# A change to a kernel

A Trainium2 kernel in Tile. Each change is traced through the code before it is run; then its result is given, and at the end why.

## The inputs

From the reference program:

~~~python
kernel_name = 'mk_seq_preln_d1_jaxref_r8_28c167'
~~~

The reference program's inputs, by name, type and shape:

~~~text
L0_attn_hidden_states: float32 [4, 1024, 256]
L0_attn_in_proj_w: float32 [768, 256]
L0_attn_dt_proj_w: float32 [256, 128]
L0_attn_dt_proj_b: float32 [256]
L0_attn_A_log: float32 [256, 32]
L0_attn_D_param: float32 [256]
L0_attn_out_proj_w: float32 [256, 256]
L0_attn_gate_w: float32 [704, 256]
L0_attn_up_w: float32 [704, 256]
L0_attn_down_w: float32 [256, 704]
L0_attn_norm1_w: float32 [256]
L0_attn_norm2_w: float32 [256]
L0_ffn_W1: float32 [1024, 256]
L0_ffn_W2: float32 [256, 1024]
L0_ffn_W3: float32 [1024, 256]
~~~

## The kernel

This version passes the check below.

~~~python
from collections import defaultdict
from contextlib import ExitStack
from functools import partial
import concourse.bass as bass
import concourse.tile as tile
from concourse import mybir
from concourse._compat import with_exitstack
F32 = mybir.dt.float32
AF = mybir.ActivationFunctionType
ALU = mybir.AluOpType
PSUM = bass.MemoryType.PSUM
DRAM = bass.MemoryType.DRAM
P = 128
BATCH, SEQ, DM = 4, 1024, 256
DFF = 704
HID = 1024
T = 512
TT = T // P
EPS = 1e-5
CZ, CXB, CC, CDT = 0, 256, 384, 640
@with_exitstack
def tile_block(ctx: ExitStack, tc: tile.TileContext, a, out):
    nc = tc.nc
    wp = ctx.enter_context(tc.tile_pool(name="w", bufs=1))
    p1 = ctx.enter_context(tc.tile_pool(name="p1", bufs=1))
    p2 = ctx.enter_context(tc.tile_pool(name="p2", bufs=2))
    p3 = ctx.enter_context(tc.tile_pool(name="p3", bufs=3))
    pda = ctx.enter_context(tc.tile_pool(name="pda", bufs=4))
    pub = ctx.enter_context(tc.tile_pool(name="pub", bufs=6))
    sm = ctx.enter_context(tc.tile_pool(name="sm", bufs=4))
    dr = ctx.enter_context(tc.tile_pool(name="dr", bufs=2, space=DRAM))
    ps_b = ctx.enter_context(tc.tile_pool(name="ps_b", bufs=1, space=PSUM))
    ps_x = ctx.enter_context(tc.tile_pool(name="ps_x", bufs=1, space=PSUM))
    ps_y = ctx.enter_context(tc.tile_pool(name="ps_y", bufs=1, space=PSUM))
    ps_m = ctx.enter_context(tc.tile_pool(name="ps_m", bufs=4, space=PSUM))
    ctx.enter_context(tc.manual_schedule())
    def dense_psum():
        return ps_m.tile([P, T], F32, tag="dense", name="dense")
    def load(name, shape, src, queue=nc.sync):
        t = wp.tile(shape, F32, tag=name, name=name)
        queue.dma_start(out=t, in_=src)
        return t
    def load_x(u):
        u["x"] = p3.tile([P, TT, DM], F32, tag="x", name="x")
        b, c = u["b"], u["c"]
        nc.sync.dma_start(
            out=u["x"], in_=a["x"][b, c * T : (c + 1) * T, :].rearrange("(t p) d -> p t d", p=P)
        )
    us = [{"b": b, "c": c} for b in range(BATCH) for c in range(SEQ // T)]
    load_x(us[0])
    n1 = load("n1", [P, 2], a["n1"])
    ident = load("ident", [P, P], a["ident"])
    win = load("win", [P, 2, 768], a["win"].rearrange("(k p) f -> p k f", p=P))
    dtw = load("dtw", [P, DM], a["dtw"])
    dtb = load("dtb", [P, 2], a["dtb"])
    nega = load("nega", [P, 64], a["alog"])
    esel = p3.tile([P, 4, P], F32, tag="si", name="esel")
    nc.sync.dma_start(out=esel, in_=a["esel"])
    n2 = load("n2", [P, 2], a["n2"])
    dpar = load("dpar", [P, 2], a["dpar"])
    rsel = load("rsel", [P, 8, 32], a["rsel"])
    mhalf = wp.tile([P, TT], F32, tag="mhalf", name="mhalf")
    nc.vector.memset(mhalf, -0.5)
    w2h = wp.tile([P, 8, DM], F32, tag="w2h", name="w2h")
    W = {}
    def load_k(name, cols, queue=nc.sync):
        W[name] = load(name, [P, 2, cols], a[name].rearrange("(k p) f -> p k f", p=P), queue)
    def load_wd():
        wd = W["wd"] = wp.tile([P, 6, DM], F32, tag="wd", name="wd")
        nc.sync.dma_start(
            out=wd[:, 0:5, :], in_=a["wd"][0:640, :].rearrange("(k p) f -> p k f", p=P)
        )
        nc.sync.dma_start(out=wd[0:64, 5, :], in_=a["wd"][640:DFF, :])
    def load_first():
        big = W["big"] = p1.tile([P, 8, T], F32, tag="big", name="w2big")
        nc.scalar.dma_start(out=big[:, :, 0:DM], in_=a["w2"].rearrange("(k p) f -> p k f", p=P))
        load_k("wg", 768, nc.scalar)
        load_k("wu", 640, nc.scalar)
        load_k("wo", DM, nc.scalar)
    def load_had():
        W["had"] = load("had", [P, P], a["had"])
    load_x(us[1])
    def wake_pe():
        p = dense_psum()
        for _ in range(3):
            nc.tensor.matmul(p, lhsT=ident, rhs=us[0]["x"][:, 0:2, :], start=True, stop=True)
    def scale_win(lo, hi):
        for k in range(2):
            w = win[:, k, lo:hi]
            nc.vector.tensor_scalar(w, w, n1[:, k : k + 1], None, ALU.mult)
    def scale_k(name, k):
        w = W[name][:, k, :]
        nc.scalar.activation(w, w, AF.Identity, scale=n2[:, k : k + 1])
    def hadamard(step):
        big = W["big"]
        src, dst = big[:, :, 0:DM], big[:, :, DM:T]
        if step % 2:
            src, dst = dst, src
        h = 1 << step
        for lo in range(8):
            if lo & h:
                continue
            nc.gpsimd.tensor_tensor(dst[:, lo, :], src[:, lo, :], src[:, lo + h, :], ALU.add)
            nc.gpsimd.tensor_tensor(dst[:, lo + h, :], src[:, lo, :], src[:, lo + h, :], ALU.subtract)
    def hadamard_end(k):
        pw = dense_psum().rearrange("p (k d) -> p k d", k=2)
        for j in range(2):
            nc.tensor.matmul(
                pw[:, j, :], lhsT=W["had"], rhs=W["big"][:, k + j, DM:T], start=True, stop=True
            )
        nc.scalar.mul(w2h[:, k : k + 2, :], pw, 1.0 / 32.0)
    def row_stats(u, src, ts, centred=True):
        if 0 in ts:
            u["mv"] = sm.tile([P, 2, TT], F32, tag="mv", name="mv")
        for t in ts:
            junk = p1.tile([P, DM], F32, tag="junk", name="junk")
            nm, ms = u["mv"][:, 0, t : t + 1], u["mv"][:, 1, t : t + 1]
            if centred:
                nc.scalar.activation(
                    junk, src[:, t, :], AF.Identity, scale=-1.0 / (16 * DM), accum_out=nm
                )
            nc.scalar.activation(
                junk,
                src[:, t, :],
                AF.Square,
                bias=nm if centred else 0.0,
                scale=1.0 / 16,
                accum_out=ms,
            )
    def row_stats_first(u, src):
        u["mv"] = sm.tile([P, 2, TT], F32, tag="mv", name="mv")
        st = sm.tile([P, TT, 6], F32, tag="st", name="st")
        ag = sm.tile([P, TT, 2], F32, tag="ag", name="ag")
        for t in range(TT):
            nc.vector.bn_stats(st[:, t, :], src[:, t, :])
        for t in range(TT):
            nc.vector.bn_aggr(ag[:, t, :], st[:, t, :])
        nc.vector.tensor_copy(u["mv"][:, 1, :], ag[:, :, 1])
        nc.vector.tensor_scalar(u["mv"][:, 0, :], ag[:, :, 0], -1.0 / 16, None, ALU.mult)
    def rsqrt_eps(dst, var):
        nc.gpsimd.tensor_scalar(dst, var, EPS, 1.0, ALU.add, ALU.mult)
        nc.gpsimd.tensor_tensor(dst, dst, mhalf, ALU.pow)
    def scaled_rows(dst, src, scale, bias, ts):
        for t in ts:
            nc.scalar.activation(
                dst[:, t, :],
                src[:, t, :],
                AF.Identity,
                bias=bias[:, t : t + 1] if bias is not None else 0.0,
                scale=scale[:, t : t + 1],
            )
    def transposes(u, src):
        u["pt"] = [dense_psum() for _ in range(2)]
        for k in range(2):
            for t in range(TT):
                nc.tensor.transpose(
                    u["pt"][k][:, t * P : (t + 1) * P], src[:, t, k * P : (k + 1) * P], ident
                )
    def transposed(u, name, copies=(nc.scalar.copy, nc.scalar.copy)):
        u[name] = p3.tile([P, 2, T], F32, tag="T", name=name)
        for k in range(2):
            copies[k](u[name][:, k, :], u["pt"][k])
    def project(w, col, n, src, dst=None):
        if dst is None:
            dst = dense_psum()
        for k in range(2):
            nc.tensor.matmul(
                dst[:n],
                lhsT=w[:, k, col : col + n],
                rhs=src[:, k, :],
                start=(k == 0),
                stop=(k == 1),
            )
        return dst
    todo = defaultdict(lambda: defaultdict(list))
    def at(tick, lane, fn, *args):
        todo[tick][lane].append(partial(fn, *args))
    def run(tick, lane):
        for fn in todo[tick].pop(lane, ()):
            fn()
    def gated(tick, u, dst, wa, wb, chunks, src, z=None):
        g = [{} for _ in chunks]
        pe_z, act_z = z[0]["z"] if z else (None, None)
        def pe(i, name, w):
            c, n = chunks[i]
            if n < P:
                both = project(W[w], c * P, 2 * n, u[src])
                g[i]["pg"], g[i]["pu"] = both, both[n:]
            else:
                g[i][name] = project(W[w], c * P, n, u[src])
        def silus():
            for i, (_, n) in enumerate(chunks):
                g[i]["si"] = p3.tile([P, T], F32, tag="si", name="si")
                nc.scalar.activation(g[i]["si"][:n], g[i]["pg"][:n], AF.Silu)
            if z:
                act_z(z[1])
        def up(i):
            n = chunks[i][1]
            g[i]["up"] = p3.tile([P, T], F32, tag="up", name="up")
            nc.scalar.copy(g[i]["up"][:n], g[i]["pu"][:n])
        def product(i):
            c, n = chunks[i]
            nc.gpsimd.tensor_tensor(u[dst][:n, c, :], g[i]["si"][:n], g[i]["up"][:n], ALU.mult)
        three = len(chunks) == 3
        steps = [(i, *s) for s in (("pg", wa), ("pu", wb)) for i in range(len(chunks))]
        steps = [s for s in steps if chunks[s[0]][1] == P or s[1] == "pg"]
        late = z and len(steps) == 6
        steps = [(pe, *s) for s in steps]
        if z:
            steps.insert(3, (pe_z, z[1]))
        for k, step in enumerate(steps):
            at(tick + k // 2, "PE", *step)
        at(tick + 1, "ACTend" if three else "ACT", silus)
        at(tick + 2, "ACT", up, 0)
        for i in range(1, len(chunks)):
            if i == 2 and late:
                at(tick + 3, "ACT", up, i)
            else:
                at(tick + 2, "ACTend", up, i)
        at(tick + 2, "POOL", product, 0)
        for i in range(1, len(chunks)):
            at(tick + 3, "POOL", product, i)
    def add_rows(tick, u, lhs, rhs, per_tick, lane="PE"):
        po = {}
        def pe(t):
            if t % 2 == 0:
                po[t // 2] = dense_psum().rearrange("p (t d) -> p t d", t=2)
            left, right = lhs(), rhs()
            n = len(left)
            for k in range(n):
                nc.tensor.matmul(
                    po[t // 2][:, t % 2, :],
                    lhsT=left[k][:, t * P : (t + 1) * P],
                    rhs=right[k],
                    start=(k == 0),
                    stop=(k == n - 1),
                )
        def add(i):
            hr = u["hr"][:, 2 * i : 2 * i + 2, :]
            nc.vector.tensor_tensor(hr, hr, po[i], ALU.add)
        for t in range(TT):
            at(tick + t // per_tick, lane, pe, t)
            if t % 2:
                at(tick + t // per_tick + 1, "DVE", add, t // 2)
    def pre(u, H):
        s = {}
        def small():
            s["small"] = t = sm.tile([P, 4, TT], F32, tag="s", name="s")
            rr, nmr = t[:, 0, :], t[:, 1, :]
            nc.gpsimd.tensor_scalar(rr, u["mv"][:, 1, :], 1.0 + EPS, EPS * EPS, ALU.mult, ALU.add)
            nc.gpsimd.tensor_tensor(rr, rr, mhalf, ALU.pow)
            nc.gpsimd.tensor_tensor(nmr, u["mv"][:, 0, :], rr, ALU.mult)
            nc.gpsimd.tensor_scalar(nmr, nmr, 16.0, None, ALU.mult)
            s["rr"], s["nmr"] = rr, nmr
        def small_end():
            r1, nm1 = (s["small"][:, i, :] for i in (2, 3))
            rsqrt_eps(r1, u["mv"][:, 1, :])
            nc.gpsimd.tensor_tensor(nm1, u["mv"][:, 0, :], r1, ALU.mult)
            nc.gpsimd.tensor_scalar(nm1, nm1, 16.0, None, ALU.mult)
            u["r1"], u["nm1"] = r1, nm1
        def un(ts):
            if 0 in ts:
                s["un"] = p1.tile([P, TT, DM], F32, tag="tok", name="un")
            scaled_rows(s["un"], u["x"], s["rr"], s["nmr"], ts)
        def un_dve(ts):
            for t in ts:
                nc.vector.tensor_scalar(
                    s["un"][:, t, :],
                    u["x"][:, t, :],
                    s["rr"][:, t : t + 1],
                    s["nmr"][:, t : t + 1],
                    ALU.mult,
                    ALU.add,
                )
        def pe_x():
            s["px"] = project(win, CXB, P, u["ut"])
            s["pr"] = project(win, CDT, P, u["ut"])
        def act_x():
            s["xb"] = p2.tile([P, T], F32, tag="tmp", name="xb")
            nc.scalar.copy(s["xb"], s["px"])
            s["raw"] = p2.tile([P, T], F32, tag="tmp", name="raw")
            nc.scalar.copy(s["raw"], s["pr"])
        def dma_xb():
            u["xbd"] = dr.tile([P, T], F32, tag="xbd", name="xbd")
            nc.sync.dma_start(out=u["xbd"], in_=s["xb"])
        def dma_xr(kv):
            if kv == 0:
                u["xr"] = p2.tile([P, 2, T], F32, tag="xr", name="xr")
            for b in range(4):
                rows = u["xbd"][32 * kv + 8 * b : 32 * kv + 8 * b + 8, :]
                nc.sync.dma_start(
                    out=u["xr"][32 * b : 32 * b + 32, kv, :],
                    in_=rows.unsqueeze(0).broadcast_to([4, 8, T]),
                )
        def pe_dt(hs=(0, 1)):
            if 0 in hs:
                s["pv"] = {}
            for h in hs:
                s["pv"][h] = dense_psum()
                nc.tensor.matmul(
                    s["pv"][h], lhsT=dtw[:, h * P : (h + 1) * P], rhs=s["raw"], start=True, stop=True
                )
        def act_dt(h):
            if h == 0:
                s["dt"] = [p2.tile([P, T], F32, tag="dt", name="dt") for _ in range(2)]
                u["dtd"] = dr.tile([2, 32, 4, T], F32, tag="dtd", name="dtd")
                u["ud"] = dr.tile([2, 32, 4, T], F32, tag="ud", name="ud")
            nc.scalar.activation(s["dt"][h], s["pv"][h], AF.Softplus, bias=dtb[:, h : h + 1])
        def dma_dt(h):
            nc.sync.dma_start(out=u["dtd"][h].rearrange("m b t -> b m t"), in_=s["dt"][h])
        def make_u(h, eng):
            s["du"] = p1.tile([P, T], F32, tag="du", name="du")
            eng.tensor_tensor(s["du"], s["dt"][h], u["xr"][:, h, :], ALU.mult)
        def dma_u(h):
            nc.sync.dma_start(out=u["ud"][h].rearrange("m b t -> b m t"), in_=s["du"])
        def pe_c(h):
            s["pc"] = project(win, CC + h * P, P, u["ut"])
        def act_c(h):
            if h == 0:
                u["cd"] = dr.tile([2, P, T], F32, tag="cd", name="cd")
            s["cc", h] = p2.tile([P, T], F32, tag="tmp", name="cc")
            nc.scalar.copy(s["cc", h], s["pc"])
        def dma_c(h):
            nc.sync.dma_start(out=u["cd"][h], in_=s["cc", h])
        def pe_z(h):
            s["pz", h] = project(win, CZ + h * P, P, u["ut"])
        def act_z(h):
            if h == 0:
                u["zs"] = p2.tile([P, 2, T], F32, tag="zs", name="zs")
            nc.scalar.activation(u["zs"][:, h, :], s["pz", h], AF.Silu)
        u["z"] = pe_z, act_z
        def pe_raw():
            s["pr"] = project(win, CDT, P, u["ut"])
        def act_raw():
            s["raw"] = p2.tile([P, T], F32, tag="tmp", name="raw")
            nc.scalar.copy(s["raw"], s["pr"])
        def pe_xb():
            s["px"] = project(win, CXB, P, u["ut"])
        def act_xb():
            s["xb"] = p2.tile([P, T], F32, tag="tmp", name="xb")
            nc.scalar.copy(s["xb"], s["px"])
        def widen():
            wx = p3.tile([P, T], F32, tag="up", name="wx")
            s["wx"] = wx.rearrange("p (k f) -> p k f", k=2)
            for k in range(2):
                nc.gpsimd.tensor_copy(
                    s["wx"][:, k, 0:P].rearrange("p (b j i) -> p b j i", b=4, j=4),
                    win[:, k, CXB : CXB + 32]
                    .rearrange("p (b i) -> p b i", b=4)
                    .unsqueeze(2)
                    .broadcast_to([P, 4, 4, 8]),
                )
                nc.gpsimd.tensor_copy(
                    s["wx"][:, k, P : 2 * P].rearrange("p (n q) -> p n q", q=4),
                    win[:, k, CXB + 64 : CXB + 96].unsqueeze(2).broadcast_to([P, 32, 4]),
                )
        def pe_xr():
            s["pxr"] = project(s["wx"], 0, P, u["ut"])
        def pe_br():
            u["pb"] = ps_b.tile([P, T], F32, tag="b", name="pb")
            project(s["wx"], P, P, u["ut"], u["pb"])
        def copy_xr():
            u["xr"] = p2.tile([P, 2, T], F32, tag="xr", name="xr")
            nc.vector.tensor_copy(u["xr"][:, 0, :], s["pxr"])
        def copy_br():
            u["br", 0] = p1.tile([P, T], F32, tag="br", name="br")
            nc.vector.tensor_copy(u["br", 0], u["pb"])
        def u_first():
            s["du"] = p1.tile([P, T], F32, tag="du", name="du")
            nc.vector.tensor_tensor(s["du"], s["dt"][0], s["pxr"], ALU.mult)
        def spread_first(b, name, src):
            p = u[name, b] = dense_psum()
            rhs = s["dt"][0] if src == "dt" else s["du"]
            nc.tensor.matmul(p, lhsT=esel[:, b, :], rhs=rhs, start=True, stop=True)
        if H == 0:
            at(-20, "DVE", row_stats_first, u, u["x"])
            at(-18, "ACT", un, (0, 1))
            at(-18, "DVE", un_dve, (2, 3))
            at(-18, "DVE", scale_win, CDT, CDT + P)
            at(-18, "DVE", scale_win, CXB, CXB + P)
            at(-19, "POOL", small)
            at(-18, "POOL", widen)
            at(-18, "POOL", small_end)
            at(-17, "PE", lambda: transposes(u, s["un"]))
            at(-17, "ACTend", transposed, u, "ut", (nc.scalar.copy, nc.vector.tensor_copy))
            at(-16, "PE", pe_raw)
            at(-16, "PE", pe_xr)
            at(-16, "DVE", scale_win, CZ, CXB)
            at(-16, "DVE", scale_win, CC, CDT)
            at(-15, "ACT", act_raw)
            at(-14, "PE", pe_dt, (0,))
            at(-14, "PE", pe_br)
            at(-13, "ACT", act_dt, 0)
            at(-13, "DVE", u_first)
            at(-13, "SP", dma_dt, 0)
            at(-13, "SP", dma_u, 0)
            for b in (0, 1):
                at(-12, "PE", spread_first, b, "pdt", "dt")
                at(-12, "PE", spread_first, b, "pu", "du")
            at(-13, "DVE", copy_xr)
            at(-13, "DVE", copy_br)
            at(-2, "PEend", pe_c, 0)
            at(-2, "ACTend", act_c, 0)
            at(-1, "SP", dma_c, 0)
            at(-2, "PEend", spread_first, 2, "pdt", "dt")
            at(-2, "PEend", spread_first, 3, "pdt", "dt")
            at(-2, "PEend", spread_first, 2, "pu", "du")
            at(-1, "PE", spread_first, 3, "pu", "du")
            at(0, "PE", pe_xb)
            at(0, "PE", pe_dt, (1,))
            at(1, "ACT", act_xb)
            at(1, "ACTend", act_dt, 1)
            at(2, "PE", pe_c, 1)
            at(2, "SP", dma_xb)
            at(3, "PE", pe_z, 0)
            at(3, "ACT", act_c, 1)
            at(4, "PE", pe_z, 1)
            at(4, "ACTend", act_z, 0)
            at(4, "ACTend", act_z, 1)
            at(3, "SPend", dma_dt, 1)
            at(3, "SPend", dma_xr, 1)
            at(5, "SPend", dma_c, 1)
            at(7, "POOL", make_u, 1, nc.gpsimd)
            at(9, "SPend", dma_u, 1)
            return
        if H == 32:
            at(0, "ACTend", lambda: row_stats(u, u["x"], (0, 1)))
            at(1, "ACTend", lambda: row_stats(u, u["x"], (2, 3)))
            at(3, "POOL", small)
            at(5, "POOL", small_end)
            at(4, "ACT", un, (0, 1))
            at(5, "ACT", un, (2, 3))
            at(6, "PE", lambda: transposes(u, s["un"]))
            at(6, "ACTend", transposed, u, "ut")
        else:
            at(H - 54, "SP", load_x, u)
            at(H - 45, "ACTend", lambda: row_stats(u, u["x"], (0, 1)))
            at(H - 43, "ACTend", lambda: row_stats(u, u["x"], (2, 3)))
            at(H - 39, "POOL", small)
            at(H - 37, "POOL", small_end)
            at(H - 32, "ACT", un, (0, 1))
            at(H - 31, "ACT", un, (2, 3))
            at(H - 30, "PE", lambda: transposes(u, s["un"]))
            at(H - 30, "ACTend", transposed, u, "ut")
        at(H - 24, "PE", pe_x)
        at(H - 23, "ACT", act_x)
        at(H - 22, "SP", dma_xb)
        at(H - 19, "SPend", dma_xr, 0)
        at(H - 17, "SPend", dma_xr, 1)
        at(H - 16, "PE", pe_dt)
        at(H - 16, "PE", pe_c, 0)
        if H == 32:
            for h in range(2):
                at(H - 11, "PE", pe_z, h)
                at(H - 11, "ACTend", act_z, h)
        at(H - 15, "ACT", act_dt, 0)
        at(H - 15, "ACT", act_dt, 1)
        at(H - 14, "ACT", act_c, 0)
        at(H - 13, "POOL", make_u, 0, nc.gpsimd)
        at(H - 13, "SPend", dma_dt, 0)
        at(H - 11, "SPend", dma_c, 0)
        at(H - 11, "SPend", dma_u, 0)
        at(H - 10, "PE", pe_c, 1)
        at(H - 9, "ACT", act_c, 1)
        at(H - 1, "SPend", dma_c, 1)
        at(H + 5, "SPend", dma_dt, 1)
        at(H + 5, "POOL", make_u, 1, nc.gpsimd)
        at(H + 7, "SPend", dma_u, 1)
    def post(u, E, other):
        s = {}
        def hr(ts):
            if 0 in ts:
                u["hr"] = p2.tile([P, TT, DM], F32, tag="hr", name="hr")
            scaled_rows(u["hr"], u["x"], u["r1"], u["nm1"], ts)
        def small2():
            t = sm.tile([P, 2, TT], F32, tag="s2", name="s2")
            r3 = t[:, 1, :]
            rsqrt_eps(r3, u["mv"][:, 1, :])
            s["r3"] = r3
        def small3():
            t = sm.tile([P, 2, TT], F32, tag="s2", name="s2")
            nm, r4 = t[:, 0, :], t[:, 1, :]
            nm16, var = u["mv"][:, 0, :], u["mv"][:, 1, :]
            rsqrt_eps(r4, var)
            nc.gpsimd.tensor_tensor(nm, nm16, r4, ALU.mult)
            nc.gpsimd.tensor_scalar(nm, nm, 16.0, None, ALU.mult)
            s["r4"], s["nm"] = r4, nm
        def hn(scale, bias):
            s["tok"] = p1.tile([P, TT, DM], F32, tag="tok", name="hn")
            scaled_rows(s["tok"], u["hr"], s[scale], s[bias] if bias else None, range(TT))
        def big(name):
            u[name] = p1.tile([P, 8, T], F32, tag="big", name=name)
        def store():
            b, c = u["b"], u["c"]
            nc.sync.dma_start(
                out=out[b, c * T : (c + 1) * T, :].rearrange("(t p) d -> p t d", p=P), in_=u["hr"]
            )
        at(E + 3, "ACT", hr, (0, 1))
        at(E + 4, "ACT", hr, (2, 3))
        add_rows(
            E + 3,
            u,
            lambda: [u["yt"][:, k, :] for k in range(2)],
            lambda: [W["wo"][:, k, :] for k in range(2)],
            4,
            "PEend",
        )
        at(E + 5, "ACTend", lambda: row_stats(u, u["hr"], (0, 1), False))
        at(E + 6, "ACTend", lambda: row_stats(u, u["hr"], (2, 3), False))
        at(E + 7, "POOL", small2)
        at(E + 8, "ACT", hn, "r3", None)
        at(E + 9, "PE", lambda: transposes(u, s["tok"]))
        at(E + 9, "ACTend", transposed, u, "ht")
        at(E + 9, "POOL", lambda: nc.gpsimd.tensor_tensor(u["hr"], u["hr"], u["x"], ALU.add))
        at(E + 10, "PE", big, "m")
        sizes = [min(P, DFF - c * P) for c in range(6)]
        chunks = list(enumerate(sizes))
        for i in range(2):
            gated(E + 10 + 3 * i, u, "m", "wg", "wu", chunks[3 * i : 3 * i + 3], "ht",
                  (other, i) if other else None)
        add_rows(
            E + 18,
            u,
            lambda: [u["m"][:n, c, :] for c, n in enumerate(sizes)],
            lambda: [W["wd"][:n, c, :] for c, n in enumerate(sizes)],
            1,
        )
        at(E + 20, "ACTend", lambda: row_stats(u, u["hr"], (0, 1)))
        at(E + 22, "ACTend", lambda: row_stats(u, u["hr"], (2, 3)))
        at(E + 23, "POOL", small3)
        at(E + 24, "ACT", hn, "r4", "nm")
        at(E + 25, "PE", lambda: transposes(u, s["tok"]))
        at(E + 25, "ACTend", transposed, u, "xt")
        at(E + 26, "PE", big, "g")
        chunks8 = [(c, P) for c in range(8)]
        for i in range(3):
            gated(E + 26 + 3 * i, u, "g", "w1", "w3", chunks8[3 * i : 3 * i + 3], "xt")
        add_rows(
            E + 36,
            u,
            lambda: [u["g"][:, c, :] for c in range(8)],
            lambda: [w2h[:, c, :] for c in range(8)],
            1,
        )
        at(E + 43, "SPend", store)
    an = nega.rearrange("p (h j b a) -> p h j b a", h=2, j=4, b=4)
    NQ = 16 * len(us)
    qs = [
        {"u": us[q // 16], "h": q // 8 % 2, "j": q // 2 % 4, "g": q % 2, "n": q % 16}
        for q in range(NQ)
    ]
    def spread(s, dst, src, b0=0, n=4):
        m = 8 * s["j"] + 4 * s["g"]
        rows = s["u"][src][s["h"], m : m + 4, b0 : b0 + n].rearrange("q b t -> q (b t)")
        nc.sync.dma_start(
            out=dst.rearrange("p b t -> p (b t)"),
            in_=rows.unsqueeze(0).broadcast_to([32, 4, n * T]),
        )
    def dma_da(q):
        s = qs[q]
        s["da"] = pda.tile([P, 4, T], F32, tag="da", name="da")
        spread(s, s["da"], "dtd")
    def dma_ub(q, half):
        s = qs[q]
        s["ub", half] = pub.tile([P, 2, T], F32, tag="ub", name="ub")
        spread(s, s["ub", half], "ud", 2 * half, 2)
    def dma_br(q):
        u, h = qs[q]["u"], qs[q]["h"]
        u["br", h] = p1.tile([P, T], F32, tag="br", name="br")
        nc.sync.dma_start(
            out=u["br", h],
            in_=u["xbd"][64 + 32 * h : 96 + 32 * h, :].unsqueeze(1).broadcast_to([32, 4, T]),
        )
    def dma_cr(q):
        s = qs[q]
        if s["g"]:
            s["cr"] = qs[q - 1]["cr"]
            return
        s["cr"] = p2.tile([P, T], F32, tag="cr", name="cr")
        src = s["u"]["cd"][s["h"], 32 * s["j"] : 32 * s["j"] + 32, :]
        nc.sync.dma_start(out=s["cr"], in_=src.unsqueeze(1).broadcast_to([32, 4, T]))
    def exp(q, b):
        s = qs[q]
        if q == 0 and b == 0:
            s["da"] = pda.tile([P, 4, T], F32, tag="da", name="da")
        da = s["da"][:, b, :]
        nc.scalar.activation(
            da,
            da if q else s["u"]["pdt", b],
            AF.Exp,
            scale=an[:, s["h"], s["j"], b, s["g"] : s["g"] + 1],
        )
    def carry_of(s):
        return s["u"]["carry"][:, s["h"], s["j"], :, s["g"]]
    def copy_b(q):
        u, h = qs[q]["u"], qs[q]["h"]
        u["pb"] = ps_b.tile([P, T], F32, tag="b", name="pb")
        nc.scalar.copy(u["pb"], u["br", h])
    def times_b(q, b0):
        s = qs[q]
        u = s["u"]
        if q == 0:
            s["bx"] = ps_x.tile([P, 2, T], F32, tag="bx", name="bx")
            for i in range(2):
                nc.vector.tensor_tensor(s["bx"][:, i, :], u["pu", b0 + i], u["br", 0], ALU.mult)
            return
        s["bx"] = ps_x.tile([P, 2, T], F32, tag="bx", name="bx")
        nc.vector.tensor_tensor(
            s["bx"], s["ub", b0 // 2], u["pb"].unsqueeze(1).broadcast_to([P, 2, T]), ALU.mult
        )
    def scan(q, b):
        s = qs[q]
        u = s["u"]
        da = s["da"][:, b, :]
        start = 0.0 if u["c"] == 0 else carry_of(s)[:, b : b + 1]
        nc.vector.tensor_tensor_scan(da, da, s["bx"][:, b % 2, :], start, ALU.mult, ALU.add)
    def times_c(q):
        s = qs[q]
        u = s["u"]
        if u["c"] == 0:
            if s["n"] == 0:
                kept = p2.tile([P, 2, 4, 4, 2], F32, tag="carry", name="carry")
                u["carry"] = us[us.index(u) + 1]["carry"] = kept
            nc.gpsimd.tensor_copy(carry_of(s), s["da"][:, :, T - 1])
        nc.gpsimd.tensor_tensor(
            s["da"], s["da"], s["cr"].unsqueeze(1).broadcast_to([P, 4, T]), ALU.mult
        )
    def sum_states(q):
        s = qs[q]
        u = s["u"]
        first, last = s["n"] % 8 == 0, s["n"] % 8 == 7
        if first:
            u["py"] = ps_y.tile([P, T], F32, tag="y", name="py")
        for b in range(4):
            nc.tensor.matmul(
                u["py"][32 * b : 32 * b + 32, :],
                lhsT=rsel[:, 2 * s["j"] + s["g"], :],
                rhs=s["da"][:, b, :],
                start=first,
                stop=last,
            )
        if last:
            at(2 * q + 4, "DVE", y_dx, u, s["h"])
            at(2 * q + 5, "POOL0", y_z, u, s["h"])
    def y_dx(u, h):
        if h == 0:
            u["yt"] = p3.tile([P, 2, T], F32, tag="T", name="yt")
        nc.vector.scalar_tensor_tensor(
            u["yt"][:, h, :], u["xr"][:, h, :], dpar[:, h : h + 1], u["py"], ALU.mult, ALU.add
        )
    def y_z(u, h):
        nc.gpsimd.tensor_tensor(u["yt"][:, h, :], u["yt"][:, h, :], u["zs"][:, h, :], ALU.mult)
    for k, u in enumerate(us):
        pre(u, 32 * k)
    for k, u in enumerate(us):
        post(u, 32 * k + 32, us[k + 2] if k + 2 < len(us) else None)
    def weights_ready():
        nc.scalar.activation(nega, nega, AF.Exp)
        nc.vector.tensor_scalar(nega, nega, -1.0, None, ALU.mult)
    at(-20, "PE", wake_pe)
    at(-18, "ACTend", load_first)
    at(-17, "ACTend", weights_ready)
    at(-2, "DVE", times_b, 0, 0)
    at(-2, "SP", dma_da, 1)
    at(-1, "SPend", dma_cr, 0)
    at(-1, "SPend", dma_cr, 1)
    loads = [
        (5, load_had),
        (9, load_wd),
        (15, load_k, "w1", HID),
        (21, load_k, "w3", HID),
    ]
    for t, *f in loads:
        at(t, "SPend", *f)
    for k in range(2):
        at(13 + k, "ACTend", scale_k, "wg", k)
        at(15 + k, "ACTend", scale_k, "wu", k)
    for i in range(3):
        at(-16 + i, "POOL", hadamard, i)
    for i in range(4):
        at(10 + i, "PE", hadamard_end, 2 * i)
    for q in range(8, NQ, 8):
        at(2 * q - 8, "SPend", dma_br, q)
        at(2 * q - 1, "ACTb", copy_b, q)
    def has(q):
        return 0 <= q < NQ
    tick = min(todo)
    while todo:
        q, half = divmod(tick, 2)
        run(tick, "PE")
        run(tick, "ACT")
        if has(q) and tick:
            times_b(q, 2 * half)
        run(tick, "ACTb")
        if has(q + 1):
            for b in (2 * half, 2 * half + 1):
                exp(q + 1, b)
        if has(q):
            scan(q, 2 * half)
        run(tick, "DVE")
        if has(q):
            scan(q, 2 * half + 1)
        run(tick, "POOL0")
        if half == 0 and has(q - 1):
            times_c(q - 1)
        run(tick, "POOL")
        if half == 1 and has(q - 1):
            sum_states(q - 1)
        run(tick, "PEend")
        run(tick, "ACTend")
        run(tick, "SP")
        for x in range(2, 6) if tick == -1 else (tick + 6,):
            if tick >= -1 and has(x // 2):
                dma_ub(*divmod(x, 2))
        if half == 1 and q >= -1:
            if has(q + 3):
                dma_da(q + 3)
            if has(q + 2) and q >= 0:
                dma_cr(q + 2)
        run(tick, "SPend")
        assert not todo[tick], (tick, list(todo[tick]))
        del todo[tick]
        tick += 1
def _laid_out(i):
    import numpy as np
    b, j, r = np.meshgrid(np.arange(4), np.arange(4), np.arange(8), indexing="ij")
    half = (32 * j + 8 * b + r).reshape(-1)
    order = np.concatenate([half, P + half])
    def cols(v):
        return v.reshape(2, P).T
    rsel = np.zeros((32, 4, 8, 32), np.float32)
    for m in range(8):
        for q in range(4):
            rsel[:, q, m, 4 * m + q] = 1.0
    esel = np.zeros((P, 4, 32, 4), np.float32)
    for k in range(4):
        for q in range(4):
            esel[32 * k + q, k, :, q] = 1.0
    esel = esel.reshape(P, 4, P)
    had = np.ones((1, 1), np.float32)
    while had.shape[0] < P:
        had = np.block([[had, had], [had, -had]])
    w = {k.split("_", 2)[2]: v for k, v in i.items()}
    win = w["in_proj_w"].T
    laid = {
        "x": w["hidden_states"],
        "win": np.concatenate([win[:, order], win[:, 256:]], axis=1),
        "dtw": w["dt_proj_w"].T[:, order],
        "dtb": cols(w["dt_proj_b"][order]),
        "alog": w["A_log"].reshape(64, 4, 32).transpose(2, 1, 0).reshape(P, 64),
        "dpar": cols(w["D_param"][order]),
        "wo": w["out_proj_w"].T[order],
        "wg": np.concatenate([w["gate_w"].T, w["up_w"].T[:, 640:]], axis=1),
        "wu": w["up_w"].T[:, :640],
        "wd": w["down_w"].T,
        "n1": cols(w["norm1_w"]),
        "n2": cols(w["norm2_w"]),
        "w1": w["W1"].T,
        "w2": w["W2"].T,
        "w3": w["W3"].T,
        "ident": np.eye(P, dtype=np.float32),
        "rsel": rsel.reshape(P, 8, 32),
        "had": had.astype(np.float32),
        "esel": esel,
    }
    return {k: np.ascontiguousarray(v) for k, v in laid.items()}
def kernel(**inputs):
    import concourse.bacc as bacc
    import numpy as np
    from concourse.bass_utils import run_bass_kernel_spmd
    laid = _laid_out({k: np.asarray(v) for k, v in inputs.items()})
    nc = bacc.Bacc("TRN2", target_bir_lowering=False, num_devices=1)
    aps = {
        k: nc.dram_tensor(f"in_{k}", v.shape, mybir.dt.from_np(v.dtype), kind="ExternalInput").ap()
        for k, v in laid.items()
    }
    out = nc.dram_tensor("out_0", (BATCH, SEQ, DM), F32, kind="ExternalOutput").ap()
    with tile.TileContext(nc) as tc:
        tile_block(tc, aps, out)
    r = run_bass_kernel_spmd(nc, [{f"in_{k}": v for k, v in laid.items()}], core_ids=[0])
    return r.results[0]["out_0"]
~~~

## The check

Each version is built for the chip and then run in the instruction-level simulator with its race detector on. The run must end, and the outputs must be finite and agree with the reference within bounds. A version can fail by a data race, a semaphore race, a deadlock, NaN or inf, wrong values, a read of memory that it has not written, or a refusal by the build. The simulator fills memory that was never written with NaN and refuses most reads of bytes that still belong to an earlier tile. Tile gives a tile its slot at its first write; tiles of one tag take their slots in the order in which the code first writes them, while other ready work may be reordered; a deadlock over slots is found when the kernel is built. The race detector takes semaphore waits and drains, with what follows from them, as order. Queue order serves between TensorE's matmuls and transposes, except in the row-tile case below; on another engine it does not order a compute instruction's write after an earlier compute instruction's read, whatever the distance. It also counts as data races, when nothing orders them, two engines on one PSUM bank and 32-partition quadrant, reads included; two matmuls from different row tiles of one tiling mode into one bank and quadrant; and two Pool instructions in which different Q7 cores both read or both write the same 16 partitions, the cores being counted from each operand's start partition. A wait on an engine's compute instruction covers its earlier compute instructions. Most reads of SBUF or PSUM bytes last written under another tensor's name are refused, padding included.

## Change 1, to the kernel above

~~~diff
--- before.py
+++ after.py
@@ -220,7 +220,7 @@
         at(tick + 2, "POOL", product, 0)
         for i in range(1, len(chunks)):
             at(tick + 3, "POOL", product, i)
-    def add_rows(tick, u, lhs, rhs, per_tick, lane="PE"):
+    def add_rows(tick, u, lhs, rhs, per_tick, lane="PE", on_pool=False):
         po = {}
         def pe(t):
             if t % 2 == 0:
@@ -238,10 +238,22 @@
         def add(i):
             hr = u["hr"][:, 2 * i : 2 * i + 2, :]
             nc.vector.tensor_tensor(hr, hr, po[i], ALU.add)
+        def evict(i):
+            ev = p3.tile([P, T], F32, tag="up", name="ev")
+            po[i] = ev.rearrange("p (t d) -> p t d", t=2), po[i]
+            nc.scalar.copy(*po[i])
+        def add_pool(i):
+            hr = u["hr"][:, 2 * i : 2 * i + 2, :]
+            nc.gpsimd.tensor_tensor(hr, hr, po[i][0], ALU.add)
         for t in range(TT):
             at(tick + t // per_tick, lane, pe, t)
             if t % 2:
-                at(tick + t // per_tick + 1, "DVE", add, t // 2)
+                after = tick + t // per_tick + 1
+                if on_pool:
+                    at(after, "ACTend", evict, t // 2)
+                    at(after + 1, "POOL", add_pool, t // 2)
+                else:
+                    at(after, "DVE", add, t // 2)
     def pre(u, H):
         s = {}
         def small():
@@ -516,7 +528,7 @@
         sizes = [min(P, DFF - c * P) for c in range(6)]
         chunks = list(enumerate(sizes))
         for i in range(2):
-            gated(E + 10 + 3 * i, u, "m", "wg", "wu", chunks[3 * i : 3 * i + 3], "ht",
+            gated(E + 10 + 4 * i, u, "m", "wg", "wu", chunks[3 * i : 3 * i + 3], "ht",
                   (other, i) if other else None)
         add_rows(
             E + 18,
@@ -541,6 +553,7 @@
             lambda: [u["g"][:, c, :] for c in range(8)],
             lambda: [w2h[:, c, :] for c in range(8)],
             1,
+            on_pool=u is not us[-1],
         )
         at(E + 43, "SPend", store)
     an = nega.rearrange("p (h j b a) -> p h j b a", h=2, j=4, b=4)
@@ -612,8 +625,14 @@
         s = qs[q]
         u = s["u"]
         da = s["da"][:, b, :]
-        start = 0.0 if u["c"] == 0 else carry_of(s)[:, b : b + 1]
+        start = float(u["c"])
         nc.vector.tensor_tensor_scan(da, da, s["bx"][:, b % 2, :], start, ALU.mult, ALU.add)
+    def start_from(q, half):
+        s = qs[q]
+        if s["u"]["c"]:
+            two = slice(2 * half, 2 * half + 2)
+            first = s["da"][:, two, 0]
+            nc.gpsimd.tensor_tensor(first, first, carry_of(s)[:, two], ALU.mult)
     def times_c(q):
         s = qs[q]
         u = s["u"]
@@ -691,6 +710,8 @@
         run(tick, "ACT")
         if has(q) and tick:
             times_b(q, 2 * half)
+            if half:
+                start_from(q, 1)
         run(tick, "ACTb")
         if has(q + 1):
             for b in (2 * half, 2 * half + 1):
@@ -704,6 +725,8 @@
         if half == 0 and has(q - 1):
             times_c(q - 1)
         run(tick, "POOL")
+        if half == 1 and has(q + 1):
+            start_from(q + 1, 0)
         if half == 1 and has(q - 1):
             sum_states(q - 1)
         run(tick, "PEend")
~~~

### Trace

**Step 1. The diff, hunk by hunk.**
- `add_rows` gains `on_pool`.
- New `evict` writes a `p3` tile of tag `up` (3 slots) from a `dense` PSUM tile. New `add_pool` adds it into `hr` on Pool. They sit at `ACTend` of `after` and `POOL` of `after + 1`.
- `gated` for the second batch of `m` chunks moves from `E + 13` to `E + 14`. It touches `dense` (4 PSUM slots), `si`, `up` and `m`.
- The last `add_rows` of every unit but the last uses `on_pool`.
- `scan` starts from 0.0 or 1.0. `start_from` multiplies column 0 of `da` by the carry on Pool.
- Two calls to `start_from` are added in the tick loop.

**Step 2. `start_from`: is the arithmetic the same?** The scan computes `state = da * state + bx`. For `c == 1` the first step was `da0 * carry + bx0`. It is now `(da0 * carry) * 1.0 + bx0`, the same value. For `c == 0` the function returns without work and the start is 0.0. Both agree with the old code.

**Step 3. `start_from`: is it placed between `exp` and `scan`?**
- Take q = 16 (unit 1, c = 1). At tick 30 (q = 15, half 0) `exp(16, 0)` and `exp(16, 1)` are issued; at tick 31 `exp(16, 2)` and `exp(16, 3)`.
- Later in tick 31 `start_from(16, 0)` covers b = 0, 1. Their scans are in tick 32.
- In tick 33 `start_from(16, 1)` covers b = 2, 3, before `scan(16, 2)` in that tick.
- The carry element for n = 0 was written by `times_c(0)` at tick 2. At the end, q = 127, `start_from(127, 0)` comes in tick 253 and `start_from(127, 1)` in tick 255.
- Shapes are [P, 2] against [P, 2], both SBUF and F32, so Pool may do it. The accesses go through tile names, so Tile adds the semaphores between ACT, Pool and DVE.

**Step 4. `evict` and `add_pool`: slots and legality.** For unit k with E = 32k + 32, the last `add_rows` starts at E + 36. Its matmuls are in E + 36 to E + 39, the evictions at `ACTend` of E + 38 and E + 40, and the Pool adds at E + 39 and E + 41. The store is at E + 43 `SPend`, after both. Pool reads only SBUF (`ev`), as the Trainium skill's PSUM page demands, since GpSimd has no PSUM port. `po[i]` is a tuple of (SBUF view, PSUM view) when `nc.scalar.copy(*po[i])` runs, both [P, 2, 256]. The tag `up` is last used by the third `g` batch (products at E + 28 and E + 29 for the earlier batches, E + 34 and E + 35 for the last), and next by the following unit at E + 44. Three slots suffice.

**Step 5. Does the later eviction overfill `dense`?** Tick E' below belongs to the next unit, E' = E + 32. The second PSUM tile is written at E' + 6 and E' + 7 and read at `ACTend` of E' + 8. `pe_x` of another unit writes two tiles at `PE` of E' + 8, giving 3 live. At `PE` of E' + 9 `transposes` adds two to `px` and `pr`: exactly 4, the evicted tile being gone. This fits.

**Step 6. The moved `gated`: data order.** The second batch has sizes 128, 128, 64. For n = 64, `both` serves `pg` and `pu`, so the filter leaves five steps, and the z step makes six: pg0, pg1 | pg2, z1 | pu0, pu1. They now fall at E + 14, E + 15, E + 16. `silus` is at `ACTend` of E + 15, `up(0)` at `ACT` of E + 16, `up(1)` and `up(2)` at `ACTend` of E + 16, products at E + 16 and E + 17. The readers of `m` start at E + 18. Data order holds.

**Step 7. The moved `gated`: what else writes `dense` in those ticks?** Take unit 0: E = 32, `other` = us[2], with H = 64.
- Tick 46 (E + 14): pg0, pg1. The first batch's pu2 was read by `up` at `ACT` of tick 45, so 2 are live.
- Tick 47: pg2 and z1, 4 live. `silus` then reads pg0, pg1, pg2, and `act_z` reads z1. Three are released. pg2 is not: `g[i]["pg"], g[i]["pu"] = both, both[n:]` keeps it for `up(2)`, at `ACTend` of tick 48. So 1 is live.
- Tick 48: pre(us[2]) has `at(H - 16, "PE", pe_dt)` and `at(H - 16, "PE", pe_c, 0)`, and 64 - 16 = 48. All `pre` calls come before `post` calls, so these stand first in lane `PE`. `pe_dt` writes two dense tiles, `pe_c` one. Live: both, pv0, pv1, pc = 4.
- Then, in the same lane, pu0 calls `dense_psum()` for a fifth tile, and pu1 for a sixth.

**Step 8. Can any of the four be released before pu0 is written?**
- `both` is released by `up(2)`, at `ACTend` of tick 48.
- pv0 and pv1 are released by `act_dt`, at H - 15 = tick 49, `ACT`.
- pc is released by `act_c(0)`, at H - 14 = tick 50, `ACT`.
- On ScalarE, `up(0)` stands ahead of all of these, in `ACT` of tick 48, and reads pu0.

So pu0 waits for a slot, every release is a ScalarE instruction behind `up(0)`, and `up(0)` waits for pu0. If the written order is kept, nothing behind `up(0)` can pass it. The cycle closes.

**Step 9. Was this count already exceeded before the change?** With the batch at E + 13, pu0 and pu1 were at E + 15, and `up(0)`, `up(1)`, `up(2)` all ran in E + 15. At tick 48 only pv0, pv1 and pc were live, 3 of 4. At E + 13 the old lane held pu2, pg0, pg1: 3. At E + 14 it held pg0, pg1, pg2, z1: 4. These ticks reached at most 4, so the overrun is new with the one-tick move.

**Step 10. Could reordering save it?** The body runs under `tc.manual_schedule()`, whose definition is not printed. The tick loop's hand-laid lanes only make sense if the written order is kept. If ready work such as `act_dt` were hoisted ahead of `up(0)`, slots would open. The printed lines give no sign of that.

**Step 11. Weighing.** The scan start and the Pool adds close. The slot overrun recurs for units 0 to 5, those with an `other`, first at tick 48, and does not depend on timing once the written order holds. It would be met while the kernel is built, ahead of any value or race check. The forecast is a deadlock over the four `dense` slots, with the unprinted scheduling mode as the remaining doubt.

Verdict before the run: it deadlocks (chance of passing: 6 in 100).

### Result

The version deadlocked.

~~~text
DeadlockException: Deadlock detected!
Tile dense_1246 (needed by I-1247, InstMatmult from kernel.py::167) is waiting for a slot of tag 'dense' (without tag= or offset=, a tile's tag is its name) of pool 'ps_m' (bufs=4); all of that tag's slots are held by dense_1204, dense_1239, dense_1241, dense_1243.
Tile da_1290 (needed by I-1291, InstDMACopy from kernel.py::568) is waiting for a slot of tag 'da' (without tag= or offset=, a tile's tag is its name) of pool 'pda' (bufs=4); all of that tag's slots are held by da_1085, da_1137, da_1180, da_1233.
If the tiles on a line above must be live at the same time, raise bufs= for their tag or give some of them another tag.
  line 801, in kernel: with tile.TileContext(nc) as tc:
~~~

## Trying a fix

Steps 7 and 8 found it: `dense_1246` fits pu0 at tick 48, its four holders `both`, pv0, pv1 and pc. The `da_1290` wait likely follows on TensorE. Moving `pe_dt` behind `up(0)` and `pe_c` one tick later keeps the batch at E + 14.

~~~diff
--- before.py
+++ after.py
@@ -460,6 +460,6 @@
         at(H - 19, "SPend", dma_xr, 0)
         at(H - 17, "SPend", dma_xr, 1)
-        at(H - 16, "PE", pe_dt)
-        at(H - 16, "PE", pe_c, 0)
+        at(H - 16, "PEend", pe_dt)
+        at(H - 15, "PE", pe_c, 0)
         if H == 32:
             for h in range(2):
~~~

At tick 48 `both`, pu0 and pu1 make three; `up(0)` frees pu0, and `pe_dt` in `PEend` brings the count to exactly four. `ACTend` then frees `both` and pu1, so `pe_c` at tick 49 makes three. `act_dt` and `act_c` still follow their producers. The risk is the zero margin at `PEend`, or a fault in the Pool scan start or eviction that the deadlock hid; both look closed by count. Chance of passing: 88 in 100.

The patched version passed the check.

The run prints no counts, but it shows that four slots now suffice, and it passes the scan start and the evictions too; the patched version was not run on a chip. The patch cures the fault and keeps the change whole. It gives up the earlier place of `pe_dt` and `pe_c(0)`, for us[1] as well, where no moved batch shares the tick. Starting the second batch at E + 13 again is another place to mend; it would take back that hunk of the change.

## Why change 1 failed

A tag with all its slots held admits a new tile only after a release; when every holder's release stands behind the reader of that new tile on the same engine, as here on ScalarE, and the written order is kept, as under `tc.manual_schedule()`, none comes. The slot limit is `bufs=4` of `ps_m`; the written order is kept because the body runs under `tc.manual_schedule()`.

Before the change, pu0 and pu1 stood at E + 15, one tick ahead of `pe_dt` and `pe_c`, and were read out in that same tick.

On a chip. The build stops while the instructions are being ordered, so no program exists and nothing reaches a chip.

The trace in hindsight. The forecast was right. Steps 7 and 8 decided it, and both hold. Step 4 is false in "products at E + 28 and E + 29 for the earlier batches": the batches start at E + 26, E + 29 and E + 32, so the earlier two have products at E + 28, E + 29 and at E + 31, E + 32; its conclusion stands. Step 10 rested on the unprinted `manual_schedule()`; the result settles that no reordering opened a slot.

To carry over. When writers of a tag's tiles move in a hand-laid schedule, recount the live tiles of that tag in each tick they now share with other work. Where the count exceeds the slots, check that at least one held slot can be released without waiting for the new tile, its reader or anything queued behind them.
